# A change to a kernel

A Trainium2 kernel in raw Bass. Each change is traced through the code before it is run; then its result is given, and at the end why.

## The inputs

The reference program's inputs, by name, type and shape:

~~~text
L0_attn_x: float32 [16, 512, 128]
L0_attn_W_in: float32 [128, 512]
L0_attn_W_xp: float32 [256, 129]
L0_attn_W_B: float32 [64, 256]
L0_attn_W_C: float32 [64, 256]
L0_attn_W_out: float32 [256, 128]
L0_attn_D: float32 [256]
L0_attn_A_log: float32 []
L0_ffn_Wg: float32 [8, 128]
L0_ffn_ln_scale: float32 [8, 128]
L0_ffn_ln_bias: float32 [8, 128]
L0_ffn_W1: float32 [8, 128, 32]
L0_ffn_b1: float32 [8, 32]
L0_ffn_W2: float32 [8, 32, 128]
L0_ffn_b2: float32 [8, 128]
L1_attn_Wq: float32 [1024, 128]
L1_attn_Wk: float32 [1024, 128]
L1_attn_Wv: float32 [128, 128]
L1_attn_Wdl: float32 [192, 128]
L1_attn_Wdt: float32 [16, 128]
L1_attn_Wout: float32 [128, 128]
L1_attn_A_log: float32 [16]
L1_attn_dt_bias: float32 [16]
L1_attn_Lp: float32 [16, 12]
L1_attn_ln_g: float32 [128]
L1_attn_ln_b: float32 [128]
L1_ffn_wf: float32 [128, 128]
L1_ffn_uf: float32 [128, 128]
L1_ffn_bf: float32 [128]
L1_ffn_wi: float32 [128, 128]
L1_ffn_ui: float32 [128, 128]
L1_ffn_bi: float32 [128]
L1_ffn_wc: float32 [128, 128]
L1_ffn_uc: float32 [128, 128]
L1_ffn_bc: float32 [128]
L1_ffn_wo: float32 [128, 128]
L1_ffn_uo: float32 [128, 128]
L1_ffn_bo: float32 [128]
L1_ffn_in_c: float32 [128]
~~~

## The kernel

This version passes the check below. Parts that the changes do not touch are left out, as marked.

~~~python
import numpy as np
B, T, D = 16, 512, 128
TILES = T // 128
INNER, STATE = 256, 64
E, HID = 8, 32
H, HS, HD = 16, 64, 8
LEVELS = 10
CHUNK = 32
NODES = 32
EPS = 1e-5
BIG = 1e30
def _weight_columns():
# ... lines 13 to 32 left out
def build(nc, x, weights, consts, out):
# ... lines 34 to 40 left out
    with ExitStack() as ctx:
# ... lines 42 to 110 left out
        lam = sb("lam", TILES * 160)
# ... lines 112 to 143 left out
        POOL_ADDS = 9
# ... lines 145 to 154 left out
        names = """ident_loaded front_loaded products_loaded consts_loaded heads_loaded loaded folded setup_ps setup_ev bias_ready G_ps G_ready Gh_ready Gl_ready gates_xh_ready gates_xl_ready
# ... lines 156 to 162 left out
            lev_abs e4_ready alpha_steps vp_ready r_ps r_copied m_ps m_copied
# ... lines 164 to 167 left out
            cp_ps cp_ready end_loaded0 end_loaded1 end_loaded2 end_sum end_tanh end_add end_pool_add end_stored""".split()
        R = {n: sem(n) for n in names}
        def later(i, n=0):
            return not (isinstance(i, int) and i == 0 and n == 0)
# ... lines 172 to 181 left out
            with eng.Fori(1, B - 1) as i:
                stages(i, i + 1)
            last()
        @block.sync
        def _(sp):
            def first():
                load_x(0)
                heads, rest, front = wat["Wq"][0], cat["sel6"][0], wat["Wvdw"][0]
                sp.dma_start(K[:, 0:rest], consts[:, 0:rest]).then_inc(R["ident_loaded"], 16)
                sp.dma_start(W[:, 0:front], weights[:, 0:front]).then_inc(R["front_loaded"], 16)
                sp.dma_start(gx[:, 0:heads - kept], weights[:, kept:heads]).then_inc(R["products_loaded"], 16)
                sp.dma_start(K[:, rest:cwidth], consts[:, rest:cwidth]).then_inc(R["consts_loaded"], 16)
                sp.dma_start(gx[:, heads - kept:wwidth - kept], weights[:, heads:wwidth]).then_inc(R["heads_loaded"], 16)
                sp.dma_start(W[:, front:kept], weights[:, front:kept]).then_inc(R["loaded"], 16)
            def load_x(j):
                if later(j):
                    sp.wait_ge(R["x1_ready"], j)
                src = x[j:j + 1] if isinstance(j, int) else x[bass.ds(j, 1)]
                sp.dma_start(view(xin[:, :], "p (a k d) -> p a k d", a=1, d=D),
                             view(src, "a (k p) d -> p a k d", p=128)).then_inc(R["x_loaded"], 16)
            def row(dram, b):
                return view(dram[b:b + 1] if isinstance(b, int) else dram[bass.ds(b, 1)], "a p n -> p (a n)")
            def store_hx(i):
                sp.wait_ge(R["vdw_ready"], 4 * i + 4)
                sp.dma_start(view(row(hx_dram, i), "p (k d) -> p k d", d=D),
                             view(vdw[:, :], "p (k c) -> p k c", k=TILES)[:, :, 144:272]).then_inc(R["hx_stored"], 16)
            def store_res(i):
                sp.wait_ge(R["res_ready"], i + 1)
                sp.dma_start(row(res_dram, i), res[:, :]).then_inc(R["res_stored"], 16)
            def load(group, hx, rs):
                for b in range(*hx):
                    sp.dma_start(end_hx[b], row(hx_dram, b)).then_inc(R[f"end_loaded{group}"], 16)
                for b in range(*rs):
                    sp.dma_start(end_res[b], row(res_dram, b)).then_inc(R[f"end_loaded{group}"], 16)
            def stages(i, j):
                if j is not None:
                    load_x(j)
                if later(i):
                    store_res(i - 1)
                store_hx(i)
            def store(b, end_view, src):
                sp.dma_start(view(out[b], "(k p) d -> p k d", p=128)[:, end_view], view(src, "p (k d) -> p k d", d=D)[:, end_view])\
                    .then_inc(R["end_stored"], 16)
            def last():
                sp.wait_ge(R["res_stored"], 16 * (B - 2))
                sp.wait_ge(R["hx_stored"], 16 * (B - 1))
                sp.wait_ge(R["x1_ready"], B)
                sp.wait_ge(R["u1_ps"], B)
                load(0, (0, 9), (0, 9))
                sp.wait_ge(R["cp_ps"], 1)
                load(1, (13, 15), (0, 0))
                sp.wait_ge(R["r_ps"], 4 * B)
                load(1, (9, 13), (0, 0))
                sp.wait_ge(R["nodes_ready"], B)
                load(2, (0, 0), (13, 14))
                sp.wait_ge(R["m_ps"], 4 * B)
                load(2, (0, 0), (9, 13))
                whole = slice(0, TILES)
                for b in range(POOL_ADDS):
                    sp.wait_ge(R["end_pool_add"], b + 1)
                    store(b, whole, end_hx[b])
                for b in range(POOL_ADDS, B - 1):
                    sp.wait_ge(R["end_add"], b + 1 - POOL_ADDS)
                    store(b, whole, end_hx[b])
                for half in range(2):
                    sp.wait_ge(R["end_add"], B - POOL_ADDS + 1 + half)
                    store(B - 1, slice(2 * half, 2 * half + 2), end_hx[B - 1])
                sp.wait_ge(R["end_stored"], 16 * (B + 1))
            schedule(sp, first, stages, last)
        @block.tensor
        def _(pe):
            def delta_weights():
                pe.wait_ge(R["front_loaded"], 16)
                pe.wait_ge(R["products_loaded"], 16)
                for q in range(2):
                    mm = pe.matmul(P1[1][:, 0:128], w("WinT", 128 * q, 128 * q + 128),
                                   spread(w("wdelta", q, q + 1), [128, 128]), start=(q == 0), stop=(q == 1))
                mm.then_inc(R["setup_ps"], 1)
            def expert_bias():
                for e in range(E):
                    mm = pe.matmul(P1[0][32 * (e % 4):32 * (e % 4) + 32, e // 4:e // 4 + 1],
                                   w("W1", HID * e, HID * e + HID), w("lnb", e, e + 1), start=True, stop=True)
                pe.wait_ge(R["consts_loaded"], 16)
                rows, at, width = k("ident", 0, 32, 32), cat["expert"][0], E * HID + 3
                for c in range(4):
                    to = slice(32 * c, 32 * c + 32)
                    pe.matmul(P1[0][to, 2:2 + width], rows, K[0:32, at:at + width], start=True, stop=True)
                    mm = pe.matmul(P1[0][to, 2 + width:2 + width + D], rows, w("b2", rows=32), start=True, stop=True)
                mm.then_inc(R["setup_ps"], 1)
            def inner_products():
                for n in range(2):
                    rows = slice(64 * n, 64 * n + 64)
                    for q in range(2):
                        mm = pe.matmul(P1[3 + n][:, 256 * q:256 * q + 256],
                                       w("WxpT", 128 * q, 128 * q + 128)[rows, :], w("WBC")[rows, :],
                                       start=True, stop=True)
                mm.then_inc(R["setup_ps"], 1)
            def scan_weights():
                pe.wait_ge(R["setup_ev"], 4)
                for n in range(2):
                    for q in range(2):
                        mm = pe.matmul(P1[2 - n][:, 0:256], w("WinT", 128 * q, 128 * q + 128),
                                       tile(y, n, 512)[:, 256 * q:256 * q + 256], start=(q == 0), stop=(q == 1))
                    mm.then_inc(R["setup_ps"], 1)
            def fold_heads(order, m):
                bank = (0, 1, 3, 4)[order % 4]
                if order < 4:
                    pe.wait_ge(R["heads_loaded"], 16)
# ... lines 290 to 458 left out
            def left_halves(i):
                pe.wait_ge(R["vp_ready"], i + 1)
                low, high, at = slice(0, 64), slice(64, 128), (0, 512, 896, 1280)
                pe.wait_ge(R["gx_copied"], 16 * i + 15)
                for n in range(TILES):
                    if n == 2:
                        pe.wait_ge(R["gx_copied"], 16 * i + 16)
                    low_mm = pe.matmul(P1[(3, 0)[n // 2]][:, 256 * (n % 2):256 * (n % 2) + 256], tile(xn1, n)[low, :],
                                       vp[low, at[n]:at[n] + 256], start=True, stop=True)
                    high_mm = pe.matmul(tile(P1[4], n), tile(xn1, n)[high, :], vp[high, at[n]:at[n] + 128],
                                        start=True, stop=True)
                    if n % 2 == 1:
                        low_mm.then_inc(R["r_ps"], 1)
                high_mm.then_inc(R["r_ps"], 1)
                pe.wait_ge(R["r_copied"], 4 * i + 1)
                for a, n in enumerate((0, 2)):
                    pe.matmul(tile(P1[3], a), tile(xn1, n), vp[:, at[n] + 256:at[n] + 384], start=True, stop=True)
                pe.matmul(tile(P1[3], 2), tile(xn1, 0), vp[:, 384:512], start=True, stop=False)
                pe.matmul(tile(P1[3], 2), tile(xn1, 1), vp[:, at[1] + 256:at[1] + 384], start=False, stop=True)\
                    .then_inc(R["r_ps"], 1)
# ... lines 479 to 577 left out
            def stages(i, j):
# ... lines 579 to 606 left out
                if i is not None:
                    pair_scores(i, 0)
                    left_halves(i)
# ... lines 610 to 664 left out
            def last():
# ... lines 666 to 677 left out
                left_halves(i)
# ... lines 679 to 693 left out
        def _(act):
# ... lines 695 to 834 left out
                if later(i):
                    act.wait_ge(R["hx_stored"], 16 * i)
                for n in range(TILES):
                    act.wait_ge(R["vdw_ps"], 4 * i + n + 1)
                    act.activation(tile(vdw, n, VDW), P1[(2 + n) % 5][:, 0:VDW], ACT.Copy)\
                        .then_inc(R["vdw_ready"], 1)
            def heads(i, a, b):
                for h in range(a, b):
                    if h == 0:
                        if later(i):
                            act.wait_ge(R["s_ps"], 4 * i)
                    act.wait_ge(R["gx_ps"], 16 * i + h + 1)
                    act.activation(tile(gx, h, T), head_bank(h)[:, :], ACT.Copy).then_inc(R["gx_copied"], 1)
            def gate_logs(i):
                act.wait_ge(R["dt_in"], i + 1)
                act.activation(dts[:, 64:128], dts[:, 0:64], ACT.Abs).then_inc(R["dt_act"], 1)
                act.wait_ge(R["dt_act"], 3 * i + 1)
                act.activation(dts[:, 128:192], dts[:, 64:128], ACT.Exp, scale=-1.0).then_inc(R["dt_act"], 1)
                act.wait_ge(R["dt_act"], 3 * i + 2)
                act.activation(dts[:, 192:256], dts[:, 128:192], ACT.Ln, bias=1.0).then_inc(R["dt_act"], 1)
            def lam_logs(i):
                if later(i):
                    act.wait_ge(R["nodes_ready"], i)
                if later(i):
                    act.wait_ge(R["alpha_steps"], i)
                act.wait_ge(R["vdw_ready"], 4 * i + 4)
                act.activation(view(lam[:, :], "p (k c) -> p k c", k=TILES),
                               view(vdw[:, :], "p (k c) -> p k c", k=TILES)[:, :, 272:432], ACT.Abs)\
                    .then_inc(R["lam_steps"], 1)
                act.wait_ge(R["lam_steps"], 3 * i + 1)
                act.activation(lam[:, :], lam[:, :], ACT.Exp, scale=-1.0).then_inc(R["lam_steps"], 1)
                act.wait_ge(R["lam_steps"], 3 * i + 2)
                act.activation(lam[:, :], lam[:, :], ACT.Ln, bias=1.0).then_inc(R["lam_steps"], 1)
            def own_values(i):
                if later(i):
                    act.wait_ge(R["y1_ps"], 4 * i)
                else:
                    act.wait_ge(R["vbd_zero"], 1)
                for c in range(4):
                    p = slice(32 * c, 32 * c + 32)
                    cp = act.activation(view(vbd[p, :], "p (n g c v) -> p n g c v", n=TILES, g=4, c=4)[:, :, :, c],
                                        view(view(vdw[p, :], "p (n c) -> p n c", n=TILES)[:, :, 0:128],
                                             "p n (g v) -> p n g v", g=4), ACT.Copy)
                cp.then_inc(R["vbd_ready"], 1)
            def level_distance(i):
                act.wait_ge(R["cgc_ps"], i + 1)
                act.activation(lev[:, :], P1[2][:, 64:320], ACT.Abs).then_inc(R["lev_abs"], 1)
            def level_decay(i):
                act.wait_ge(R["lev_abs"], i + 1)
                if later(i):
                    act.wait_ge(R["vp_ready"], i)
# ... lines 886 to 897 stand in the diff
                if a == 0 and later(i):
                    act.wait_ge(R["m_ps"], 4 * i)
                    act.wait_ge(R["ob_ready"], i)
                    act.wait_ge(R["c_ready"], B if isinstance(i, int) else i)
                for n in range(a, b):
                    cols = 384 if n == 3 else 512
                    act.wait_ge(R["r_ps"], 4 * i + n + 1)
                    act.activation(rs[:, 512 * n:512 * n + cols], P1[(3, 0, 4, 3)[n]][:, 0:cols], ACT.Copy)\
                        .then_inc(R["r_copied"], 1)
            def node_matrices(i):
                act.wait_ge(R["nodesT_ready"], i + 1)
                for g in range(4):
                    act.wait_ge(R["m_ps"], 4 * i + g + 1)
                    src = view(P1[(4, 3)[g % 2]][:, 0:480], "p (a n e) -> p a n e", a=4, e=HD)
                    dst = view(ms[:, 0:1920], "p (n g a e) -> p g a n e", g=4, a=4, e=HD)[:, g]
                    for a in range(4):
                        cp = act.activation(dst[:, a], src[:, a], ACT.Copy)
                    cp.then_inc(R["m_copied"], 1)
            def project_out(i):
                act.wait_ge(R["ytT_ps"], i + 1)
                act.activation(ytT[:, :], P1[1][:, :], ACT.Copy).then_inc(R["ytT_ready"], 1)
            def recurrence(i, n):
                ps, done = (("f_ps", "tf_ready"), ("i_ps", "ti_ready"), ("g_ps", "tg_ready"))[n]
                act.wait_ge(R[ps], i + 1)
                act.activation((tf, ti, tg)[n][:, :], P0[n][:, :], ACT.Tanh, bias=w("gate_b", n, n + 1),
                               scale=(0.5, 0.5, 1.0)[n]).then_inc(R[done], 1)
            def end_tanh(b):
                act.wait_ge(R["end_sum"], b + 1)
                if b >= POOL_ADDS + 3:
                    act.wait_ge(R["end_add"], b - 2 - POOL_ADDS)
                act.activation(end_hx[b] if b < POOL_ADDS else P0[b % 3][:, :], end_hx[b], ACT.Tanh).then_inc(R["end_tanh"], 1)
            def stages(i, j):
                if i is not None:
                    values(i)
                if i is not None and j is not None:
                    rstd0(j)
                if i is not None:
                    heads(i, 0, 2)
                    gate_logs(i)
                    heads(i, 2, 4)
                if j is not None:
                    turned_n(j)
                if i is not None:
                    heads(i, 4, 5)
                if j is not None:
                    turned_h(j)
                if i is not None:
                    heads(i, 5, 6)
                    lam_logs(i)
                if i is not None:
                    heads(i, 6, 8)
                if j is not None:
                    delta(j)
                if i is not None:
                    heads(i, 8, 10)
                    level_distance(i)
                    heads(i, 10, 11)
                    level_decay(i)
                    heads(i, 11, 12)
                if j is not None:
                    xi_copy(j)
                if i is not None:
                    heads(i, 12, 14)
# ... lines 961 to 973 stand in the diff
                if j is not None:
                    gate_tanh(j, 0)
                    gate_tanh(j, 1)
                    gate_gelu(j, 0)
                    gate_gelu(j, 1)
                    logs()
                if j is not None:
                    rstd(j, mv1[:, :], sm1, "mv1_ready", "ln1_ready", "r1_ready")
                    if i is not None:
                        gelus()
                        recurrence(i, 0)
                        recurrence(i, 1)
                    turned1(j)
                    chunk_order(j)
                    high_part(j)
                    if i is not None:
                        recurrence(i, 2)
                        logs()
                if i is not None:
                    project_out(i)
            def last():
                i = B - 1
                values(i)
                gate_logs(i)
                lam_logs(i)
                rstd2(i - 1)
                heads(i, 0, 4)
                exps()
                recurrence(i, 0)
                recurrence(i, 1)
                heads(i, 4, 6)
                recurrence(i, 2)
                heads(i, 6, 8)
                level_distance(i)
# ... lines 1008 to 1017 stand in the diff
                    end_tanh(b)
                project_out(i)
                logs()
                rstd2(i)
            schedule(act, first, stages, last)
        @block.vector
        def _(dve):
            steps = [0]
            def step(ins):
                steps[0] += 1
                ins.then_inc(R["folded"], 1)
                dve.wait_ge(R["folded"], steps[0])
            def expert_weights():
                step(dve.tensor_scalar(hide[:, :], k("alpha_mask", 0, 1), -1e4, None, ALU.mult))
                step(dve.tensor_scalar(neg_ident[:, :], ident, -1.0, None, ALU.mult))
                for end in (k("sel6"), k("sel7")):
                    step(dve.tensor_tensor(end, end, ident, ALU.subtract))
                dve.wait_ge(R["setup_ps"], 2)
                step(dve.tensor_copy(th[:, 512:512 + E * HID + 3 + D], P1[0][:, 2:2 + E * HID + 3 + D]))
                dve.tensor_tensor(bias_u[:, :], P1[0][:, 0:2], w("b1"), ALU.add).then_inc(R["bias_ready"], 1)
                step(dve.tensor_tensor(view(expert_b[:, :], "p (c x) -> p c x", c=4),
                                       spread(th[:, 512:512 + E * HID].unsqueeze(1), [128, 4, E * HID]),
                                       spread(k("own_chunk").unsqueeze(2), [128, 4, E * HID]), ALU.mult))
                w1 = view(w("W1"), "p (e h) -> p e h", e=E)
                step(dve.tensor_tensor(w1, w1, spread(w("lns").unsqueeze(2), [128, E, HID]), ALU.mult))
                step(dve.tensor_scalar(w("Wout0"), w("Wout0"), 0.5, None, ALU.mult))
            def expert_sums():
                at = 512 + E * HID
                b2_part, b2 = th[:, at:at + 3], th[:, at + 3:at + 3 + D]
                first_part, part, rest, total = b2_b[:, 0:128], th[:, 0:128], th[:, 128:256], th[:, 256:384]
                step(dve.memset(total, 0.0))
                for n in range(3):
                    step(dve.tensor_copy(first_part, b2 if n == 0 else rest))
                    step(dve.tensor_copy(part, first_part))
                    if n < 2:
                        step(dve.tensor_tensor(rest, b2 if n == 0 else rest, part, ALU.subtract))
                    step(dve.scalar_tensor_tensor(total, part, b2_part[:, n:n + 1], total, ALU.mult, ALU.add))
                step(dve.tensor_tensor(view(b2_b[:, :], "p (c d) -> p c d", c=4), spread(total.unsqueeze(1), [128, 4, D]),
                                       spread(k("own_chunk").unsqueeze(2), [128, 4, D]), ALU.mult))
            def later_weights():
                step(dve.tensor_tensor_scan(upto[:, :], spread(ones[:, 0:1], [128, 128]), ident, 0.0, ALU.mult, ALU.add))
                dve.wait_ge(R["loaded"], 16)
                dl = w("Wvdw", 128, 288)
                step(dve.tensor_tensor(dl, dl, w("Lp"), ALU.mult))
                by_level = view(dl, "p (h l) -> p h l", l=LEVELS)
                step(dve.tensor_copy(view(th[:, 0:64], "p (l h) -> p h l", h=H), by_level[:, :, 6:10]))
                step(dve.tensor_copy(view(th[:, 64:160], "p (h l) -> p h l", l=6), by_level[:, :, 0:6]))
                step(dve.tensor_copy(w("Wvdw", 128, 272), w("Wvdw", 288, 432)))
                step(dve.tensor_copy(w("Wvdw", 272, 432), th[:, 0:160]))
                step(dve.tensor_scalar(w("gates_c"), w("gates_c"), 0.5, None, ALU.mult))
                step(dve.tensor_scalar(w("gate_b", 0, 2), w("gate_b", 0, 2), 0.5, None, ALU.mult))
# ... lines 1069 to 1097 left out
            def first():
# ... lines 1099 to 1111 left out
                scans(0)
# ... lines 1113 to 1200 left out
            def scans(j):
                dve.wait_ge(R["decay0_ready"], j + 1)
                for q in range(2):
                    dve.wait_ge(R[f"bx{q}_ready"], j + 1)
                    dve.tensor_tensor_scan(tile(y, q, T), decay0[:, :], tile(y, q, T), 0.0, ALU.mult, ALU.add)\
                        .then_inc(R[f"h{q}_ready"], 1)
# ... lines 1207 to 1286 left out
            def node_lams(i):
                dve.wait_ge(R["lamx_ready"], i + 1)
                if later(i):
                    dve.wait_ge(R["lev_ps"], 4 * i)
                l = low_levels()
                own = view(lam_own[:, :], "p (m l) -> p m l", l=6)
                nd = view(nodes[:, :], "p (k h n) -> p k h n", k=TILES, n=NODES)
                at = 0
                for level in range(5, 0, -1):
                    count = CHUNK >> level
                    dve.tensor_tensor(nd[:, :, :, at:at + count], spread(l[:, :, :, level:level + 1], [128, TILES, H, count]),
                                      spread(member[:, at:at + count].unsqueeze(1).unsqueeze(1), [128, TILES, H, count]), ALU.mult)
                    at += count
                dve.tensor_copy(view(nodes[:, :], "p (m n) -> p m n", n=NODES)[:, :, at:at + 1], own[:, :, 5:6])\
                    .then_inc(R["nodes_ready"], 1)
            def node_rows(i):
                dve.wait_ge(R["nodes_ready"], i + 1)
                if later(i):
                    dve.wait_ge(R["lam_ps"], 2 * i)
                dve.transpose(nodesT[:, :], nodes[:, :]).then_inc(R["nodesT_ready"], 1)
            def token_sums(i):
                dve.wait_ge(R["cgT_ps"], i + 1)
                if later(i):
                    dve.wait_ge(R["diff_ready"], 4 * i)
                dve.tensor_copy(cgt[:, :], P1[2][:, 0:64]).then_inc(R["cgt_ready"], 1)
            def level_weights(i):
                high = view(view(lam[:, :], "p (k c) -> p k c", k=TILES)[:, :, 0:64], "p k (l h) -> p l k h", h=H)
                rows = lambda ap, n: view(ap, "p (l k h) -> p l k h", l=n, k=TILES)
                dve.wait_ge(R["lam_ready"], i + 1)
                dve.wait_ge(R["e4_ready"], i + 1)
                for n, at in enumerate((0, 128)):
                    dve.scalar_tensor_tensor(rows(tile(alpha, n, 64), 1)[:, 0], rows(e4[:, at:at + 64], 1)[:, 0],
                                             k("alpha_mask", TILES * n, TILES * n + 1), high[:, n], ALU.mult, ALU.mult)
                for n in (2, 3):
                    last = dve.tensor_tensor(rows(tile(alpha, n, 64), 1)[:, 0], rows(e4[:, 64 * n + 64:64 * n + 128], 1)[:, 0],
                                             high[:, n], ALU.mult)
                last.then_inc(R["alpha_steps"], 1)
            def token_rows(i):
                dve.wait_ge(R["cgt_ready"], i + 1)
                if later(i):
                    dve.wait_ge(R["y1_ps"], 4 * i)
                dve.transpose(view(pair[:, :], "p (m t) -> p m t", t=CHUNK), spread(cgt[:, :].unsqueeze(2), [128, 64, CHUNK]))\
                    .then_inc(R["cgrow_ready"], 1)
            def pair_lams(i, n):
                dve.wait_ge(R["decay_ready"], 4 * i + n + 1)
                dve.wait_ge(R["lam_ps"], 2 * i + n // 2 + 1)
                dve.tensor_tensor(tile(pair, n, 512), tile(pair, n, 512), P1[(2, 0)[n % 2]][:, :], ALU.mult)\
                    .then_inc(R["dlam_ready"], 1)
            def pair_weights(i, n):
                dve.wait_ge(R["s_ps"], 4 * i + n + 1)
                dve.wait_ge(R["dlam_ready"], 4 * i + n + 1)
                dve.tensor_tensor(tile(pair, n, 512), tile(pair, n, 512), P1[1][:, :], ALU.mult)\
# ... lines 1339 to 1344 stand in the diff
                    o = view(lv[:, 128 * at:128 * (at + count)], "p (l h e) -> p l h e", l=count, e=HD)
                    p = view(P1[0][:, 128 * at:128 * (at + count)], "p (l h e) -> p l h e", l=count, e=HD)
                    last = dve.tensor_tensor(o, p, spread(al[:, level:level + count].unsqueeze(3), [128, count, H, HD]),
                                             ALU.mult)
                last.then_inc(R["lev_ready"], 1)
                dve.wait_ge(R["lev_ready"], 4 * i + n + 1)
                count = sum(r[2] for r in runs)
                dve.tensor_reduce(lvs[:, :], view(lv[:, 0:128 * count], "p (l v) -> p v l", l=count), AX.X, ALU.add)\
                    .then_inc(R["levsum_ready"], 1)
            def own_heads(i, n):
                dve.wait_ge(R["y1_ps"], 4 * i + n + 1)
                if later(i, n // 2):
                    dve.wait_ge(R["y2_ps"], 4 * i + n - 1)
                dve.tensor_tensor(view(tile(ym, n % 2, 512), "p (m a e) -> p m a e", m=16, a=4),
                                  view(P1[3][:, :], "p (m a e) -> p m a e", m=16, a=4),
                                  spread(k("own_head").unsqueeze(1).unsqueeze(3), [128, 16, 4, HD]), ALU.mult)\
                    .then_inc(R["ym_ready"], 1)
            def tile_sum(i, n):
                dve.wait_ge(R["y2_ps"], 4 * i + n + 1)
                dve.wait_ge(R["levsum_ready"], 4 * i + n + 1)
                if n == 0:
                    if later(i):
                        dve.wait_ge(R["ytT_ps"], i)
                dve.tensor_tensor(tile(yt, n), lvs[:, :], P1[4][:, 0:128], ALU.add).then_inc(R["yt_ready"], 1)
            def attention_out(i):
                dve.wait_ge(R["wo_ps"], i + 1)
                dve.wait_ge(R["skip_ready"], i + 1)
                dve.tensor_tensor(ob[:, :], P1[1][:, :], skip[:, :], ALU.add).then_inc(R["ob_ready"], 1)
            def stats2(i):
                dve.wait_ge(R["ob_ready"], i + 1)
                stats(ob, st2, mv2, "st2_ready", "mv2_ready", i)
            def norm2(i):
                dve.wait_ge(R["r2_ready"], i + 1)
                normalise(skip, ob, mv2, sm2[:, 4:8]).then_inc(R["n_ready"], 1)
            def recurrence(i):
                dve.wait_ge(R["tf_ready"], i + 1)
                if later(i):
                    dve.wait_ge(R["c_ready"], i)
                dve.scalar_tensor_tensor(tf[:, :], tf[:, :], 1.0, cell[:, :], ALU.add, ALU.mult)
                dve.wait_ge(R["tg_ready"], i + 1)
                dve.wait_ge(R["ti_ready"], i + 1)
                dve.scalar_tensor_tensor(ti[:, :], ti[:, :], 1.0, tg[:, :], ALU.add, ALU.mult).then_inc(R["ig_ready"], 1)
                dve.wait_ge(R["ig_ready"], i + 1)
                dve.wait_ge(R["g_ps"], i + 1)
                dve.scalar_tensor_tensor(cell[:, :], tf[:, :], 0.5, ti[:, :], ALU.mult, ALU.add).then_inc(R["c_ready"], 1)
            def cell_out():
                dve.wait_ge(R["cp_ps"], 1)
                dve.tensor_tensor(view(c_out[:, :], "p (k d) -> p k d", d=D), view(P0[0][:, :], "p (k d) -> p k d", d=D),
                                  spread(w("bo").unsqueeze(1), [128, TILES, D]), ALU.add).then_inc(R["cp_ready"], 1)
            def end_add(b):
                dve.wait_ge(R["end_tanh"], b + 1)
                if b == POOL_ADDS:
                    dve.wait_ge(R["end_loaded2"], 16 * 5)
                if b == B - 2:
                    dve.wait_ge(R["res_ready"], B - 1)
                if b == B - 1:
                    dve.wait_ge(R["res_init"], B)
                dve.tensor_tensor(end_hx[b], P0[b % 3][:, :], end_res[b], ALU.add).then_inc(R["end_add"], 1)
            def stages(i, j):
                if j is not None:
                    norm0(j)
                if i is not None:
                    gate_inputs(i)
                if j is not None:
                    second_norm0(j)
                if i is not None:
                    gates1(i)
                    if later(i):
                        attention_out(i - 1)
                    token_sums(i)
                    token_rows(i)
                if j is not None:
                    turn_logits(j)
                if i is not None:
                    lam_sum(i)
                    fold_own(i)
# ... lines 1421 to 1445 stand in the diff
                    if later(i):
                        norm2(i - 1)
                    level_sum(i, 0)
                    tile_sum(i, 0)
                if j is not None:
                    gate0(j, 0)
                if i is not None:
                    own_heads(i, 1)
                    pair_weights(i, 2)
                    level_sum(i, 1)
                    tile_sum(i, 1)
                if j is not None:
                    gate0(j, 1)
                if i is not None:
                    own_heads(i, 2)
                    level_sum(i, 2)
                    pair_weights(i, 3)
                    tile_sum(i, 2)
                    level_sum(i, 3)
                if j is not None:
                    sum0(j)
                    norm1(j)
                if i is not None:
                    own_heads(i, 3)
                    tile_sum(i, 3)
                if j is not None:
                    low_part(j)
                if i is not None and j is not None:
                    recurrence(i)
            def last_attention_out():
                dve.wait_ge(R["wo_ps"], B)
                dve.wait_ge(R["res_ready"], B - 1)
                dve.tensor_tensor(ob[:, :], P1[1][:, :], xn1[:, :], ALU.add).then_inc(R["ob_ready"], 1)
            def last_norm():
                dve.wait_ge(R["mv2_ready"], B)
                for n in range(TILES):
                    last = dve.scalar_tensor_tensor(tile(skip, n), tile(ob, n), mv2[:, 2 * n:2 * n + 1], w("lng"),
                                                    ALU.subtract, ALU.mult)
                last.then_inc(R["n_ready"], 1)
                dve.wait_ge(R["r2_ready"], B)
                dve.wait_ge(R["n_ready"], B)
                dve.wait_ge(R["end_add"], B - POOL_ADDS)
                for n in range(TILES):
                    done = dve.scalar_tensor_tensor(tile(end_hx[B - 1], n), tile(skip, n), sm2[:, 4 + n:5 + n],
                                                    tile(end_hx[B - 1], n), ALU.mult, ALU.add)
                    if n % 2 == 1:
                        done.then_inc(R["end_add"], 1)
            def last():
                i = B - 1
                attention_out(i - 1)
                gate_inputs(i)
                stats2(i - 1)
                gates1(i)
                norm2(i - 1)
                token_sums(i)
                token_rows(i)
# ... lines 1502 to 1516 stand in the diff
                tile_sum(i, 0)
                own_heads(i, 1)
                pair_weights(i, 2)
                level_sum(i, 1)
                tile_sum(i, 1)
                end_add(POOL_ADDS)
                own_heads(i, 2)
                pair_weights(i, 3)
                level_sum(i, 2)
# ... lines 1526 to 1537 stand in the diff
                last_norm()
            schedule(dve, first, stages, last)
        @block.gpsimd
        def _(pool):
            def residual(j):
                pool.wait_ge(R["x1_ready"], j + 1)
                if later(j):
                    pool.wait_ge(R["res_stored"], 16 * j)
                pool.tensor_tensor(view(res[:, :], "p (k d) -> p k d", d=D), view(x1[:, :], "p (k d) -> p k d", d=D),
                                   spread(w("lnbias").unsqueeze(1), [128, TILES, D]), ALU.add).then_inc(R["res_init"], 1)
            def pair_differences(i):
                pool.wait_ge(R["loaded"], 16)
                pool.wait_ge(R["cgrow_ready"], i + 1)
                for n in range(TILES):
                    pw = view(tile(pair, n, 512), "p (m t) -> p m t", t=CHUNK)
                    pool.tensor_tensor(pw, pw, spread(cgt[:, H * n:H * n + H].unsqueeze(2), [128, H, CHUNK]), ALU.subtract)\
                        .then_inc(R["diff_ready"], 1)
            def level_values(i):
                if later(i):
                    pool.wait_ge(R["r_ps"], 4 * i)
                pool.wait_ge(R["e4_ready"], i + 1)
                at = 0
                for n, runs in enumerate((((0, 4),), ((0, 2), (3, 1)), ((0, 3),), ((0, 2),))):
                    v = view(vdw[:, VDW * n:VDW * n + 128], "p (h e) -> p h e", e=HD)
                    e = view(e4[:, 64:320], "p (l k h) -> p k l h", l=4, k=TILES)[:, n]
                    for level, count in runs:
                        last = pool.tensor_tensor(view(vp[:, at:at + 128 * count], "p (s h e) -> p s h e", s=count, e=HD),
                                                  spread(v.unsqueeze(1), [128, count, H, HD]),
                                                  spread(e[:, level:level + count].unsqueeze(3), [128, count, H, HD]),
                                                  ALU.mult)
                        at += 128 * count
                last.then_inc(R["vp_ready"], 1)
            def keep_skip(i):
                pool.wait_ge(R["loaded"], 16)
                if later(i):
                    pool.wait_ge(R["ob_ready"], i)
                pool.tensor_copy(skip[:, :], xn1[:, :]).then_inc(R["skip_ready"], 1)
            def finish(i):
                pool.wait_ge(R["n_ready"], i + 1)
                pool.tensor_tensor(view(skip[:, :], "p (k d) -> p k d", d=D), view(skip[:, :], "p (k d) -> p k d", d=D),
                                   spread(w("lng").unsqueeze(1), [128, TILES, D]), ALU.mult).then_inc(R["ng_ready"], 1)
                pool.wait_ge(R["ng_ready"], i + 1)
                pool.tensor_tensor(res[:, :], res[:, :], skip[:, :], ALU.add).then_inc(R["res_ready"], 1)
            def last_residual():
                pool.wait_ge(R["x1_ready"], B)
                pool.wait_ge(R["xn1_ready"], B)
                pool.tensor_tensor(view(x1[:, :], "p (k d) -> p k d", d=D), view(x1[:, :], "p (k d) -> p k d", d=D),
                                   spread(w("lnbias").unsqueeze(1), [128, TILES, D]), ALU.add).then_inc(R["res_init"], 1)
            def end_sum(b):
                rows = lambda ap: view(ap, "p (k d) -> p k d", d=D)
                hx = view(vdw[:, :], "p (k c) -> p k c", k=TILES)[:, :, 144:272] if b == B - 1 else rows(end_hx[b])
                pool.tensor_tensor(rows(end_hx[b]), hx, rows(c_out[:, :]), ALU.add).then_inc(R["end_sum"], 1)
            def end_add(b):
                pool.wait_ge(R["end_tanh"], b + 1)
                pool.tensor_tensor(end_hx[b], end_hx[b], end_res[b], ALU.add).then_inc(R["end_pool_add"], 1)
            def last():
# ... lines 1594 to 1606 left out
                for b in range(POOL_ADDS):
                    end_add(b)
# ... lines 1609 to 1711 left out
~~~

## The check

Each version is built for the chip and then run in the instruction-level simulator with its race detector on. The run must end, and the outputs must be finite and agree with the reference within bounds. A version can fail by a data race, a semaphore race, a deadlock, NaN or inf, wrong values, a read of memory that it has not written, or a refusal by the build. The simulator fills memory that was never written with NaN and refuses most reads of bytes that still belong to an earlier tile.

## Change 1, to the kernel above

~~~diff
--- before.py
+++ after.py
@@ -886,12 +886,12 @@
                 act.activation(e4[:, 0:64], lev[:, 0:64], ACT.Exp, scale=-1.0)
                 act.activation(e4[:, 64:128], lev[:, 0:64], ACT.Exp, bias=hide[:, 0:1], scale=-1.0)
                 act.activation(e4[:, 128:320], lev[:, 64:256], ACT.Exp, scale=-1.0).then_inc(R["e4_ready"], 1)
-            def pair_distance(i):
-                for n in range(TILES):
+            def pair_distance(i, a, b):
+                for n in range(a, b):
                     act.wait_ge(R["diff_ready"], 4 * i + n + 1)
                     act.activation(tile(pair, n, 512), tile(pair, n, 512), ACT.Abs).then_inc(R["diff_abs"], 1)
-            def pair_decay(i):
-                for n in range(TILES):
+            def pair_decay(i, a, b):
+                for n in range(a, b):
                     act.wait_ge(R["diff_abs"], 4 * i + n + 1)
                     act.activation(tile(pair, n, 512), tile(pair, n, 512), ACT.Exp, scale=-1.0).then_inc(R["decay_ready"], 1)
             def left_halves(i, a, b):
@@ -961,13 +961,18 @@
                 if j is not None:
                     decay(j)
                 if i is not None:
+                    pair_distance(i, 0, 2)
                     heads(i, 14, H)
+                    pair_distance(i, 2, TILES)
+                    pair_decay(i, 0, 1)
+                    left_halves(i, 0, 1)
+                    pair_decay(i, 1, 2)
+                    left_halves(i, 1, 3)
+                    pair_decay(i, 2, 3)
+                    left_halves(i, 3, TILES)
+                    pair_decay(i, 3, TILES)
                     if later(i):
                         rstd2(i - 1)
-                    pair_distance(i)
-                    left_halves(i, 0, 2)
-                    pair_decay(i)
-                    left_halves(i, 2, TILES)
                     own_values(i)
                     node_matrices(i)
                 gelus()
@@ -1008,10 +1013,14 @@
                 level_decay(i)
                 heads(i, 8, 11)
                 heads(i, 11, H)
-                pair_distance(i)
-                left_halves(i, 0, 2)
-                pair_decay(i)
-                left_halves(i, 2, TILES)
+                pair_distance(i, 0, TILES)
+                pair_decay(i, 0, 1)
+                left_halves(i, 0, 1)
+                pair_decay(i, 1, 2)
+                left_halves(i, 1, 3)
+                pair_decay(i, 2, 3)
+                left_halves(i, 3, TILES)
+                pair_decay(i, 3, TILES)
                 own_values(i)
                 node_matrices(i)
                 for b in range(B):
@@ -1339,6 +1348,8 @@
                     .then_inc(R["w_ready"], 1)
             def level_sum(i, n):
                 dve.wait_ge(R["lev_ps"], 4 * i + n + 1)
+                if n == 0:
+                    dve.wait_ge(R["alpha_steps"], i + 1)
                 al = view(alpha[:, :], "p (l k h) -> p k l h", l=4, k=TILES)[:, n]
                 runs = [[(0, 0, 2)], [(0, 0, 3)], [(0, 0, 2), (2, 3, 1)], [(0, 0, 4)]][n]
                 for at, level, count in runs:
@@ -1421,25 +1432,24 @@
                 if j is not None:
                     delta(j)
                 if i is not None:
-                    level_weights(i)
-                    if later(i):
-                        stats2(i - 1)
                     node_lams(i)
                     node_rows(i)
                 if j is not None:
                     scan_inputs(j)
+                    scans(j)
                 if i is not None:
                     pair_lams(i, 0)
                     pair_weights(i, 0)
                     pair_lams(i, 1)
-                if j is not None:
-                    scans(j)
-                if i is not None:
+                    if later(i):
+                        stats2(i - 1)
                     pair_lams(i, 2)
                     pair_lams(i, 3)
                 if j is not None:
                     scan_outs(j)
                     top1(j)
+                if i is not None:
+                    level_weights(i)
                 if i is not None:
                     own_heads(i, 0)
                     pair_weights(i, 1)
@@ -1502,15 +1512,15 @@
                 lam_sum(i)
                 fold_own(i)
                 recurrence(i)
-                level_weights(i)
                 dve.wait_ge(R["c_ready"], B)
                 node_lams(i)
+                node_rows(i)
                 cell_out()
-                node_rows(i)
                 pair_lams(i, 0)
                 pair_weights(i, 0)
                 for n in range(1, TILES):
                     pair_lams(i, n)
+                level_weights(i)
                 own_heads(i, 0)
                 pair_weights(i, 1)
                 level_sum(i, 0)
@@ -1526,12 +1536,10 @@
                 tile_sum(i, 2)
                 end_add(POOL_ADDS + 1)
                 level_sum(i, 3)
+                own_heads(i, 3)
                 end_add(POOL_ADDS + 2)
-                end_add(POOL_ADDS + 3)
-                own_heads(i, 3)
-                end_add(POOL_ADDS + 4)
                 tile_sum(i, 3)
-                for b in range(POOL_ADDS + 5, B):
+                for b in range(POOL_ADDS + 3, B):
                     end_add(b)
                 last_attention_out()
                 stats2(i)
~~~

### Trace

1. The diff in order.
- ACT `pair_distance` and `pair_decay` take ranges `(a, b)`; buffer `pair`, semaphores `diff_ready`, `diff_abs`, `decay_ready`.
- ACT `stages`: distances 0-1 now run before `heads(i, 14, H)`; decays interleave with the `left_halves` copies (`rs`, banks P1[3], P1[0], P1[4]); `rstd2(i - 1)` moves behind them.
- ACT `last`: the same interleaving.
- DVE `level_sum`: new wait `alpha_steps >= i + 1` at n == 0.
- DVE `stages`: `level_weights(i)` (reads `lam`, `e4`, writes `alpha`) moves from before `node_lams(i)` to after `top1(j)`; `stats2(i - 1)` moves behind `pair_lams(i, 1)`; `scans(j)` moves up.
- DVE `last`: `level_weights(i)` moves behind `node_lams`, `node_rows`, `cell_out` and all `pair_lams`; `node_rows` moves before `cell_out`.
- DVE `last`: `own_heads(i, 3)` moves up, `end_add` calls shift.

2. Range split on ACT: are all four tiles covered once and in order? In `stages`, distances run (0,2), (2,4) and decays 0, 1, 2, 3. `diff_abs` reaches 4i+4 before decay 0, which needs 4i+1. For i=0, decay 3 needs 4. In `last` the sets are also complete. `decay_ready` rises 4i+1 to 4i+4 in tile order, and `pair_lams(i, n)` waits `4 * i + n + 1`. This closes.

3. Copies: `left_halves` ranges (0,1), (1,3), (3,4) wait `r_ps` 4i+1, +2, +3, +4. PE raises `r_ps` three times, then waits `r_copied >= 4 * i + 1`. Copy 0 comes after only decay 0, which needs Pool's differences and no later copy. PE then raises the fourth. No cycle appears here. Copy 0 empties bank P1[3] before PE reuses it.

4. Could distances before heads 14 and 15 block PE? They need `diff_ready` 4i+2, from `cgrow_ready`, from `token_rows`, which stands before the moved DVE calls. That path needs `cgt_ready` and the earlier iteration's `y1_ps`, neither of which depends on heads 14 or 15 of this iteration. The visible path has no cycle.

5. `alpha`, read after write on DVE: the Trainium skill's page on VectorE's perf modes warns that the drain does not make a same-engine read-after-write safe. `level_weights` writes four tiles and increments on the last. `level_sum(i, 0)` now waits `alpha_steps >= i + 1`; for i=0 that is 1, for i=15 it is 16. The increment stands earlier on the same queue in both `stages` and `last`. The new wait closes this.

6. `lam` and `e4` in steady state: can ACT overwrite them before the delayed `level_weights` reads? `lam_logs(i)` has `act.wait_ge(R["nodes_ready"], i)` and `act.wait_ge(R["alpha_steps"], i)`. For i=1 it needs `alpha_steps` 1, the end of `level_weights(0)`. `level_decay(i)` comes after `lam_logs(i)` on ACT, so `e4` has the same guard. For i=15 the wait is 15. ACT is covered.

7. Removed early waits: `level_weights` carried `lam_ready` and `e4_ready` ahead of `node_lams`. `node_lams` still waits `lamx_ready`; `fold_own` and `low_levels`, which decide what that implies, are left out. For bank P1[2], PE's `left_halves` waits `vp_ready`, and Pool raises it after `e4_ready`, hence after ACT read `lev` from P1[2]. PE's place for the lambda products is left out.

8. `scans(j)` moved up: it waits `decay0_ready` and both `bx` semaphores. ACT issues `decay(j)` before the first `pair_distance`, and `scan_inputs(j)` precedes on DVE. `stats2(i - 1)` before `pair_lams(i, 2)` needs `ob_ready` i, raised by the earlier `attention_out(i - 1)`. ACT reaches `rstd2(i - 1)` after all decays, before DVE's `norm2(i - 1)` needs its result. No cycle.

9. The ending's `end_add` moves: ACT's `end_tanh(12)`, (13), (14), (15) wait `end_add` 1, 2, 3, 4. DVE order is end_add 9, 10, 11, then `tile_sum(i, 3)`, then 12 and on. `end_tanh(15)` needs the fourth, end_add(12), which itself needs only `end_tanh` 13. `project_out` follows and needs `tile_sum` results already queued. This drains.

10. Who else touches `lam` in the ending? Engine waits in step 6 cover only ACT. SP has `sp.wait_ge(R["nodes_ready"], B)` and then `load(2, (0, 0), (13, 14))`, a DMA of one 512-column tile into `end_res[13]`. The definition of `end_res` is left out. What storage does `nodes_ready` B release? It is raised when `node_lams(15)` has finished reading the low columns of `lam`, and `lam_logs` uses that semaphore to protect `lam`. `lam` has TILES * 160 = 640 columns, room for 512. `lam_own`, 64 × 6 = 384 columns as viewed, is too small for one tile, and `nodes` itself is still read by `node_rows` afterwards. The fit is `end_res[13]` over `lam`.

11. Numbers for that load. Before the change, DVE `last` ran `level_weights(15)`, then `wait c_ready`, then `node_lams(15)`; its `nodes_ready` increment to 16 came after both readers of `lam`. After the change, `nodes_ready` reaches 16, then DVE still runs `node_rows`, `cell_out`, `pair_lams` 0-3 and `pair_weights` 0 before `level_weights(15)` reads `high`, columns 0-63 of each 160-column tile.

12. Does another SP wait supply the order? Ahead of the load are `res_stored` 224, `hx_stored` 240, `x1_ready` 16, `u1_ps` 16, `cp_ps` 1, `r_ps` 64. `r_ps` 64 needs ACT's copy 0 (`r_copied` 61), which stands after decay 0 only. None needs `alpha_steps` 16. `m_ps` 64 comes after this load. So the DMA and the read of `lam` are unordered. `level_weights` must pass `pair_lams(15, 3)`, needing decay 3, so the DMA can well land first and put residual rows where lambda values are expected.

13. Weighing: steps 2-6, 8 and 9 close on printed lines. The ending's load of `end_res[13]`, gated by `nodes_ready` B, no longer covers the delayed read of `lam`; the race detector should report it before values are compared. The one unseen link is the alias, which sizes and the choice of semaphore support. A data race is the forecast.

Verdict before the run: it fails with a data race (chance of passing: 10 in 100).

### Result

The version failed with a data race.

~~~text
RaceCondition: Single-core race (core 0)
READ(lam) without proper synchronization with prior op WRITE(lam) that updates end_loaded2 to 16, but this READ only waited on end_loaded2 >= 0. The prior op is SDMA packets on HWDGE queue of SP (qSPDynamicHW) engines 0,1,2,3,4,5,6,7,8,9,10,11,12,13,14,15 (#75 on engine 0).
Prior Instruction I-127 :  SP DMACopy wait:S[nodes_ready]>=16 out=[dt.float32@lam_set:[[640, 128], [1, 512]]] in=[dt.float32@res_scratch_set+851968:[[512, 128], [1, 512]]] queue=qSPDynamicHW mode=Copy oob_is_err=True cce_op=AluOpType.bypass single_packet=False ant_dge_precooked=True  update:S[end_loaded2]+=16
Current Instruction I-2911 : DVE TensorScalarPtr wait:S[e4_ready]>=16 out=[dt.float32@alpha_set:[[256, 128], [1, 64]]] in=[dt.float32@e4_set:[[320, 128], [1, 64]], dt.float32@K_set+744:[[1047, 128], [1, 1]], dt.float32@lam_set:[[640, 128], [160, 4], [1, 16]]] op0=AluOpType.mult reverse0=False op1=AluOpType.mult reverse1=False apply_transpose=False is_tensor_scalar_addr=False is_scalar_tensor_tensor=True is_tensor_tensor_scan=False negate_second_output=False 
~~~

## Trying a fix

Steps 10 to 12 found this: I-127 is SP's `end_loaded2` load into `lam` behind `nodes_ready` 16, and I-2911 is the read of `lam` in the delayed `level_weights(15)`. SP must also await `alpha_steps` B; only this load needs it, so DVE keeps the new order.

~~~diff
--- before.py
+++ after.py
@@ -234,4 +234,5 @@
                 load(1, (9, 13), (0, 0))
                 sp.wait_ge(R["nodes_ready"], B)
+                sp.wait_ge(R["alpha_steps"], B)
                 load(2, (0, 0), (13, 14))
                 sp.wait_ge(R["m_ps"], 4 * B)
~~~

`alpha_steps` reaches 16 only after the last `level_weights` has read `lam`, so the load follows both readers. The wait adds no cycle on printed lines: `level_weights(15)` precedes `end_add(POOL_ADDS)`, the first DVE call needing `end_loaded2`, and needs none of SP's later loads. Left-out aliases and PSUM bank orders could still hide a second race behind the shifted DVE calls, but a pass is the likelier outcome. Chance of passing: 85 in 100.

The patched version passed the check.

The pass confirms that the added wait removes the reported race; the patched version was not run on a chip. It cures the fault. SP gives up starting the `end_res[13]` load, and the loads queued behind it, before `level_weights(15)` is done; DVE keeps its new order. That "only this load needs it" rests partly on left-out buffer definitions.

## Why change 1 failed

The rule, from the code and the message: a DMA into reused storage must be ordered after every earlier read of the bytes that it overwrites, whichever name the buffer has. In the kernel before the change, the in-order DVE queue put `level_weights(15)` ahead of `node_lams(15)`, so one semaphore covered both. The result on a chip could be wrong as well: by the Trainium skill's page "Trainium Architecture — The Big Picture", the engines run in parallel and synchronize only through semaphores, and no wait on the printed lines puts SP's load after the read, so residual rows could replace the lambda values (not run).

The trace in hindsight. The forecast was right, and steps 10 to 12 decided it: the storage, the late reader and the missing wait. Step 10 inferred the alias from sizes and from the choice of `nodes_ready`, since the definition of `end_res` is left out; the message settles it by naming `lam_set` as the load's destination. Step 7 rests on left-out lines for `low_levels`, `fold_own` and the PE order; the pass of the patched version shows no fault there in the simulator.

To carry over. When a read is moved later past an instruction whose semaphore releases its buffer, find every waiter on that semaphore in all engines, including DMA loads in the ending that reuse the buffer under another name, and check that each one that overwrites what the moved read reads is still ordered after that read, by its own wait or through another.
